# Fused cross-attention and FP4 FFN kernel: semaphore waits around the PSUM bank shared by the probability and key transposes

A Trainium2 kernel in raw Bass, reviewed for correctness before it was run.

## The reference

~~~python
import numpy as np
import jax
import jax.numpy as jnp
def _softmax(x, axis=-1):
    return jax.nn.softmax(x, axis=axis)
def _gelu(x):
    return jax.nn.gelu(x, approximate=True)
def _silu(x):
    return jax.nn.silu(x)
def _sigmoid(x):
    return jax.nn.sigmoid(x)
def _layernorm(x, axis=-1, eps=1e-05):
    m = jnp.mean(x, axis=axis, keepdims=True)
    v = jnp.var(x, axis=axis, keepdims=True)
    return (x - m) / jnp.sqrt(v + eps)
def _scatter_add(tgt, idx, src, axis=0):
    return tgt.at[idx].add(src)
def _segment_sum(src, seg, n):
    return jax.ops.segment_sum(src, seg, n)
kernel_name = 'mk_xattn_ffn_d1_seqx_r8_156796'
def setup_inputs(seed: int=0):
    np.random.seed(seed)
    _w = jnp.asarray
    def _rec_inputs():
        import jax
        import jax.numpy as jnp
        _rk = jax.random.key(seed)
        x = -0.0003929 + 0.9999 * jax.random.normal(jax.random.fold_in(_rk, 1), (8, 128, 256), jnp.float32)
        _lenS = 128 - jax.random.randint(jax.random.fold_in(_rk, 7), (8,), 0, max(1, 128 // 4) + 1, jnp.int32)
        _lenS2 = 128 - jax.random.randint(jax.random.fold_in(_rk, 8), (8,), 0, max(1, 128 // 4) + 1, jnp.int32)
        _ctx_1024P = jax.random.normal(jax.random.fold_in(_rk, 11), (8, 16, 128), jnp.float32)
        _ctx_1024c = jax.random.dirichlet(jax.random.fold_in(_rk, 511), 0.3 * jnp.ones((16,), jnp.float32), (8, 128))
        _ctx_1024t = jnp.einsum('bsk,bkd->bsd', _ctx_1024c, _ctx_1024P)
        _ctx_1024t = _ctx_1024t * jax.lax.rsqrt(jnp.mean(jnp.square(_ctx_1024t)) + 1e-12) * 0.953939
        ctx_1024 = 0.000227908 + 0.99994 * (_ctx_1024t + 0.3 * jax.random.normal(jax.random.fold_in(_rk, 611), (8, 128, 128), jnp.float32))
        return (x, ctx_1024)
    x, ctx_1024 = _rec_inputs()
    def _L0_xattn_setup():
        import jax, jax.numpy as jnp
        import numpy as np
        EPS = 1e-05
        def rmsnorm(x, g, eps=EPS):
            var = jnp.mean(jnp.square(x), axis=-1, keepdims=True)
            return x * jax.lax.rsqrt(var + eps) * g
        key = jax.random.key(seed)
        ks = jax.random.split(key, 8)
        B, Sq, Skv = (2, 512, 64)
        dim, cdim, H, D = (256, 128, 16, 128)
        inner = H * D
        s = lambda f: 1.0 / np.sqrt(f)
        return {'hidden_states': jax.random.normal(ks[0], (B, Sq, dim), jnp.float32), 'encoder_hidden_states': jax.random.normal(ks[1], (B, Skv, cdim), jnp.float32), 'Wq': jax.random.normal(ks[2], (dim, inner), jnp.float32) * s(dim), 'Wk': jax.random.normal(ks[3], (cdim, inner), jnp.float32) * s(cdim), 'Wv': jax.random.normal(ks[4], (cdim, inner), jnp.float32) * s(cdim), 'Wo': jax.random.normal(ks[5], (inner, dim), jnp.float32) * s(inner), 'gq': jnp.ones((D,), jnp.float32), 'gk': jnp.ones((D,), jnp.float32)}
    _L0_xattn_all = _L0_xattn_setup()
    _L0_xattn_in = {k: v for k, v in _L0_xattn_all.items() if k in ('Wq', 'Wk', 'Wv', 'Wo', 'gq', 'gk')}
    del _L0_xattn_all
    def _L0_ffn_setup():
        import jax, jax.numpy as jnp
        import numpy as np
        BLOCK_SIZE = 32
        HIDDEN_SIZE = 256
        MLP_DIM = 2048
        NVFP4_LUT = jnp.array([0.0, 0.5, 1.0, 1.5, 2.0, 3.0, 4.0, 6.0, 0.0, -0.5, -1.0, -1.5, -2.0, -3.0, -4.0, -6.0], dtype=jnp.float32)
        def dequant_nvfp4(W_packed, scales, block=BLOCK_SIZE):
            N = W_packed.shape[0]
            low = W_packed & 15
            high = W_packed >> 4 & 15
            idx = jnp.stack([low, high], axis=-1).reshape(N, -1)
            vals = NVFP4_LUT[idx]
            K = vals.shape[1]
            vals = vals.reshape(N, K // block, block) * scales[:, :, None]
            return vals.reshape(N, K)
        key = jax.random.key(seed)
        ks = jax.random.split(key, 7)
        x = jax.random.normal(ks[0], (4, 32, HIDDEN_SIZE), dtype=jnp.float32)
        gate_W_packed = jax.random.randint(ks[1], (MLP_DIM, HIDDEN_SIZE // 2), 0, 32, dtype=jnp.int32)
        gate_scales = jax.random.uniform(ks[2], (MLP_DIM, HIDDEN_SIZE // BLOCK_SIZE), dtype=jnp.float32) * 0.1 + 0.001
        up_W_packed = jax.random.randint(ks[3], (MLP_DIM, HIDDEN_SIZE // 2), 0, 32, dtype=jnp.int32)
        up_scales = jax.random.uniform(ks[4], (MLP_DIM, HIDDEN_SIZE // BLOCK_SIZE), dtype=jnp.float32) * 0.1 + 0.001
        down_W_packed = jax.random.randint(ks[5], (HIDDEN_SIZE, MLP_DIM // 2), 0, 32, dtype=jnp.int32)
        down_scales = jax.random.uniform(ks[6], (HIDDEN_SIZE, MLP_DIM // BLOCK_SIZE), dtype=jnp.float32) * 0.1 + 0.001
        return {'x': x, 'gate_W_packed': gate_W_packed, 'gate_scales': gate_scales, 'up_W_packed': up_W_packed, 'up_scales': up_scales, 'down_W_packed': down_W_packed, 'down_scales': down_scales}
    _L0_ffn_all = _L0_ffn_setup()
    _L0_ffn_in = {k: v for k, v in _L0_ffn_all.items() if k in ('gate_W_packed', 'gate_scales', 'up_W_packed', 'up_scales', 'down_W_packed', 'down_scales')}
    del _L0_ffn_all
    return {'x': x, 'ctx_1024': ctx_1024, 'L0_xattn_Wq': _L0_xattn_in['Wq'], 'L0_xattn_Wk': _L0_xattn_in['Wk'], 'L0_xattn_Wv': _L0_xattn_in['Wv'], 'L0_xattn_Wo': _L0_xattn_in['Wo'], 'L0_xattn_gq': _L0_xattn_in['gq'], 'L0_xattn_gk': _L0_xattn_in['gk'], 'L0_ffn_gate_W_packed': _L0_ffn_in['gate_W_packed'], 'L0_ffn_gate_scales': _L0_ffn_in['gate_scales'], 'L0_ffn_up_W_packed': _L0_ffn_in['up_W_packed'], 'L0_ffn_up_scales': _L0_ffn_in['up_scales'], 'L0_ffn_down_W_packed': _L0_ffn_in['down_W_packed'], 'L0_ffn_down_scales': _L0_ffn_in['down_scales']}
def reference(x, ctx_1024, L0_xattn_Wq, L0_xattn_Wk, L0_xattn_Wv, L0_xattn_Wo, L0_xattn_gq, L0_xattn_gk, L0_ffn_gate_W_packed, L0_ffn_gate_scales, L0_ffn_up_W_packed, L0_ffn_up_scales, L0_ffn_down_W_packed, L0_ffn_down_scales):
    import jax
    import jax.numpy as jnp
    def _L0_xattn_ref(hidden_states, encoder_hidden_states, Wq, Wk, Wv, Wo, gq, gk):
        import jax, jax.numpy as jnp
        import numpy as np
        EPS = 1e-05
        def rmsnorm(x, g, eps=EPS):
            var = jnp.mean(jnp.square(x), axis=-1, keepdims=True)
            return x * jax.lax.rsqrt(var + eps) * g
        B, Sq, _ = hidden_states.shape
        Skv = encoder_hidden_states.shape[1]
        D = gq.shape[0]
        H = Wq.shape[1] // D
        scale = 1.0 / np.sqrt(D)
        q = (hidden_states @ Wq).reshape(B, Sq, H, D)
        k = (encoder_hidden_states @ Wk).reshape(B, Skv, H, D)
        v = (encoder_hidden_states @ Wv).reshape(B, Skv, H, D)
        q = rmsnorm(q, gq)
        k = rmsnorm(k, gk)
        scores = jnp.einsum('bqhd,bkhd->bhqk', q, k) * scale
        attn = jax.nn.softmax(scores, axis=-1)
        out = jnp.einsum('bhqk,bkhd->bqhd', attn, v)
        out = out.reshape(B, Sq, H * D)
        return out @ Wo
    def _L0_ffn_ref(x, gate_W_packed, gate_scales, up_W_packed, up_scales, down_W_packed, down_scales):
        import jax, jax.numpy as jnp
        import numpy as np
        BLOCK_SIZE = 32
        HIDDEN_SIZE = 256
        MLP_DIM = 2048
        NVFP4_LUT = jnp.array([0.0, 0.5, 1.0, 1.5, 2.0, 3.0, 4.0, 6.0, 0.0, -0.5, -1.0, -1.5, -2.0, -3.0, -4.0, -6.0], dtype=jnp.float32)
        def dequant_nvfp4(W_packed, scales, block=BLOCK_SIZE):
            N = W_packed.shape[0]
            low = W_packed & 15
            high = W_packed >> 4 & 15
            idx = jnp.stack([low, high], axis=-1).reshape(N, -1)
            vals = NVFP4_LUT[idx]
            K = vals.shape[1]
            vals = vals.reshape(N, K // block, block) * scales[:, :, None]
            return vals.reshape(N, K)
        B, S, H = x.shape
        xt = x.reshape(B * S, H)
        Wg = dequant_nvfp4(gate_W_packed, gate_scales)
        Wu = dequant_nvfp4(up_W_packed, up_scales)
        Wd = dequant_nvfp4(down_W_packed, down_scales)
        gate = jnp.einsum('th,nh->tn', xt, Wg)
        up = jnp.einsum('th,nh->tn', xt, Wu)
        gelu = jnp.tanh(0.7978845608028654 * (gate + 0.044715 * gate ** 3)) * gate * 0.5 + gate * 0.5
        inter = gelu * up
        out = jnp.einsum('tn,hn->th', inter, Wd)
        return out.reshape(B, S, H)
    x = x + _L0_xattn_ref(_layernorm(x, axis=-1), ctx_1024, L0_xattn_Wq, L0_xattn_Wk, L0_xattn_Wv, L0_xattn_Wo, L0_xattn_gq, L0_xattn_gk)
    x = x + _L0_ffn_ref(_layernorm(x, axis=-1), L0_ffn_gate_W_packed, L0_ffn_gate_scales, L0_ffn_up_W_packed, L0_ffn_up_scales, L0_ffn_down_W_packed, L0_ffn_down_scales)
    return x
_drawn_inputs = setup_inputs
def setup_inputs(seed=0):
    import zlib
    import numpy as np
    out = dict(_drawn_inputs(seed))
    spreads = {'L0_xattn_gq': (1.0, 0.2), 'L0_xattn_gk': (1.0, 0.2)}
    factors = {}
    for name, (base, spread) in spreads.items():
        noise = np.random.default_rng([zlib.crc32(name.encode()), seed]).standard_normal(out[name].shape)
        drawn = base * np.exp(spread * noise) if base else spread * noise
        out[name] = jnp.asarray(drawn.astype(out[name].dtype))
    for name, factor in factors.items():
        out[name] = (out[name] * factor).astype(out[name].dtype)
    return out
~~~

## The kernel before

This version failed with a data race:

~~~text
PsumBankConflict: PSUM bank conflict (core 0): PE WRITE(bank2) and the earlier Activation READ(bank2) both use PSUM bank 2, partitions 0-31, and nothing orders them: the earlier instruction is Activation instruction #299 and engine PE is only synchronized with Activation instructions through #298. Two engines may not access one 2048-byte PSUM bank within the same 32-partition quadrant at the same time, reads included and whether or not their bytes overlap (here partitions 0-127 on Activation and 0-127 on PE): the bank is one single-ported RAM per partition and the hardware does not arbitrate. On trn2 the NEFF runs to completion and NRT reports TRAINIUM_NC_ERROR_TYPE_PSUM_COLLISION (NRT_EXEC_COMPLETED_WITH_ERR, code 1004), a colliding read can return corrupted data and a colliding Activation or DVE write is mostly dropped; measured for every pairing of a PE write, an Activation read or write and a DVE read or write in one block, clean across quadrants and across banks. Order the two with a semaphore wait, or put them on different banks. (neuron-cc's scheduler fences such pairs, in a pass concourse does not run; Tile serializes the accesses to each PSUM bank.)
Prior Instruction I-451 : ACT Activation wait:S[p_turned]>=29 out=[dt.float16@pt_ring_set:[[2048, 128], [1, 512]]] in=[dt.float32@bank2_set:[[512, 128], [1, 512]], 0, 1024, 0] func=ActivationFunctionType.Copy  update:S[pt_hi]++1
[cut]
~~~

~~~python
from contextlib import ExitStack
import concourse.bass as bass
from concourse import mybir
from concourse.alu_op_type import AluOpType as ALU
ACT = mybir.ActivationFunctionType
AX_X = mybir.AxisListType.X
F32 = mybir.dt.float32
F16 = mybir.dt.float16
BF16 = mybir.dt.bfloat16
I32 = mybir.dt.int32
U16 = mybir.dt.uint16
P = 128
B, T, DIM = 8, 128, 256
CD = 128
H, D = 16, 128
INNER = H * D
MLP = 2048
BLK = 32
KD = DIM // P
HG = 4
NG = H // HG
NS = B * NG
CH = MLP // (2 * P)
HT = 512
EPS = 1e-5
S_X = 2.0 ** 8
S_W = 2.0 ** 10
S_C = 2.0 ** 7
S_M = 2.0 ** 10
S_Q = 2.0 ** 6
S_K = 2.0 ** 8
S_P = 2.0 ** 10
S_U = 2.0 ** 7
S_F = 2.0 ** 5
S_I = 2.0 ** 3
FP4_BIAS = 2.0 ** 14
def part(view, n, shape):
    names = "abcd"[:len(shape)]
    sizes = dict(zip(names, shape))
    return view[:, 0:n].rearrange(f"p ({' '.join(names)}) -> p {' '.join(names)}", **sizes)
def need(eng, sem, value):
    if not isinstance(value, int) or value > 0:
        eng.wait_ge(sem, value)
def xattn_ffn(nc, x, ctx, ctx_t, wq, wk, wv_t, wo, gq, gk, packed, scales, out):
    with ExitStack() as stack:
        def sb(name, shape, dt):
            return stack.enter_context(nc.sbuf_tensor(name, shape, dt))
        def sem(name):
            return stack.enter_context(nc.semaphore(name))
        bank = [stack.enter_context(nc.psum_tensor(f"bank{i}", [P, 512], F32)) for i in range(8)]
        x_sb = sb("x_sb", [P, B, DIM], F32)
        xt_hi = sb("xt_hi", [P, KD, B * T], F16)
        xt_lo = sb("xt_lo", [P, KD, B * T], F16)
        wq_hi = sb("wq_hi", [P, KD, INNER], F16)
        wq_lo = sb("wq_lo", [P, KD, INNER], F16)
        wk_hi = sb("wk_hi", [P, INNER], F16)
        wk_lo = sb("wk_lo", [P, INNER], F16)
        ct_hi = sb("ct_hi", [P, B * T], F16)
        ct_lo = sb("ct_lo", [P, B * T], F16)
        cx_hi = sb("cx_hi", [P, B * CD], F16)
        cx_lo = sb("cx_lo", [P, B * CD], F16)
        m_hi = sb("m_hi", [P, H, DIM], F16)
        m_lo = sb("m_lo", [P, H, DIM], F16)
        ident = sb("ident", [P, P], F32)
        ones = sb("ones", [P, 1], F32)
        mhalf = sb("mhalf", [P, B], F32)
        gains = sb("gains", [P, 3], F32)
        NF = CH * 3 * DIM
        stage = sb("stage", [P, 2 * NF], F32)
        wq_f = part(stage[:, 0:4096], 4096, (KD, INNER))
        wk_f = stage[:, 4096:6144]
        wv_f = stage[:, 6144:8192]
        wo_f = stage[:, 8192:12288]
        codes = stage[:, 0:NF].bitcast(I32)
        scale_f = stage[:, NF:2 * NF]
        ffn = sb("ffn", [P, 4 * NF], F16)
        wf_hi = ffn[:, 0:2 * NF]
        wf_lo = ffn[:, 2 * NF:4 * NF]
        xn1 = ffn[:, 0:4096].bitcast(F32)
        ct_f = ffn[:, 4096:6144].bitcast(F32)
        cx_f = ffn[:, 6144:8192].bitcast(F32)
        wv_hi, wv_lo = ffn[:, 8192:10240], ffn[:, 10240:12288]
        wo_hi, wo_lo = ffn[:, 12288:16384], ffn[:, 16384:20480]
        q_ring = sb("q_ring", [P, 2, 4, 512], F16)
        k_ring = sb("k_ring", [P, 2, 4, 512], F16)
        u_ring = sb("u_ring", [P, 2, 2, 512], F16)
        pt_ring = sb("pt_ring", [P, 2, 2, 512], F16)
        q_sq = sb("q_sq", [P, 512], F32)
        k_sq = sb("k_sq", [P, HG, T], F32)
        kn = sb("kn", [P, 2, 512], F32)
        prob = sb("prob", [P, 2, 512], F32)
        pn = sb("pn", [P, 2, 512], F32)
        kms = sb("kms", [P, 4, HG], F32)
        kss = sb("kss", [P, 4, HG], F32)
        k_rstd = sb("k_rstd", [P, 4, HG], F32)
        qms = sb("qms", [P, 4, HG], F32)
        q_rstd = sb("q_rstd", [P, 4, HG], F32)
        top = sb("top", [P, 4, HG], F32)
        neg_top = sb("neg_top", [P, 4, HG], F32)
        den = sb("den", [P, 4, HG], F32)
        rden = sb("rden", [P, 4, HG], F32)
        stats = sb("stats", [P, B, 6], F32)
        mean_var = sb("mean_var", [P, B, 2], F32)
        var_eps = sb("var_eps", [P, B], F32)
        rstd = sb("rstd", [P, B], F32)
        def flat(ring):
            return ring[:, :, :, :].rearrange("p a b n -> p (a b n)")
        xn2 = flat(q_ring).bitcast(F32)
        mag = part(flat(k_ring)[:, 0:1536], 1536, (2, 768))
        sgn = part(flat(k_ring)[:, 1536:3072], 1536, (2, 768))
        code16 = flat(k_ring)[:, 3072:3840].bitcast(U16)
        sc_hi = flat(u_ring)[:, 0:768].bitcast(BF16)
        sc_lo = flat(u_ring)[:, 768:1536]
        y = kn[:, :, :].rearrange("p a n -> p (a n)")
        x_in = [sem(f"x_in{i}") for i in range(2)]
        W_NAMES = ("wq0", "wq1", "ct", "wk", "wv", "wo0", "wo1", "cx")
        w_in = {n: sem(f"{n}_in") for n in W_NAMES}
        gains_in, codes_in = sem("gains_in"), sem("codes_in")
        out_done = sem("out_done")
        const_done, gain_done = sem("const_done"), sem("gain_done")
        dve_self = sem("dve_self")
        pool_self = sem("pool_self")
        w_hi, w_lo = sem("w_hi"), sem("w_lo")
        ln_var, ln_rstd, ln_norm = sem("ln_var"), sem("ln_rstd"), sem("ln_norm")
        ln_turned, ln_hi, ln_lo = sem("ln_turned"), sem("ln_hi"), sem("ln_lo")
        m_prod, m_hi_done, m_lo_done = sem("m_prod"), sem("m_hi_done"), sem("m_lo_done")
        k_proj, k_turned, q_proj, q_sumsq = sem("k_proj"), sem("k_turned"), sem("q_proj"), sem("q_sumsq")
        scores, p_turned, mixed, out_proj = sem("scores"), sem("p_turned"), sem("mixed"), sem("out_proj")
        k_squared, kt_hi, q_squared = sem("k_squared"), sem("kt_hi"), sem("q_squared")
        exps, pt_hi = sem("exps"), sem("pt_hi")
        k_summed, k_meansq, k_normed, kt_lo = sem("k_summed"), sem("k_meansq"), sem("k_normed"), sem("kt_lo")
        q_meansq, q_lo, topped, neg_topped = sem("q_meansq"), sem("q_lo"), sem("topped"), sem("neg_topped")
        rden_done, pt_lo, u_hi, u_lo = sem("rden_done"), sem("pt_lo"), sem("u_hi"), sem("u_lo")
        residual = sem("residual")
        k_rstd_done, q_rstd_done, p_normed = sem("k_rstd_done"), sem("q_rstd_done"), sem("p_normed")
        sc_hi_done, decoded = sem("sc_hi_done"), sem("decoded")
        gate_up, gelued, hidden, h_hi, h_lo = (sem(n) for n in ("gate_up", "gelued", "hidden", "h_hi", "h_lo"))
        down, y_done = sem("down"), sem("y_done")
        splits = [
            ("wq0", wq_f[:, 0, :], wq_hi[:, 0, :], wq_lo[:, 0, :], S_W),
            ("wq1", wq_f[:, 1, :], wq_hi[:, 1, :], wq_lo[:, 1, :], S_W),
            ("ct", ct_f, ct_hi[:, :], ct_lo[:, :], S_C),
            ("wk", wk_f, wk_hi[:, :], wk_lo[:, :], S_W),
            ("wv", wv_f, wv_hi, wv_lo, S_W),
            ("wo0", wo_f[:, 0:2048], wo_hi[:, 0:2048], wo_lo[:, 0:2048], S_W),
            ("wo1", wo_f[:, 2048:4096], wo_hi[:, 2048:4096], wo_lo[:, 2048:4096], S_W),
            ("cx", cx_f, cx_hi[:, :], cx_lo[:, :], S_C),
        ]
        MG = H // 2
        def valid(b, off):
            return not isinstance(b, int) or 0 <= NG * b + off < NS
        def steps(eng, step):
            for s in range(-3, NG):
                step(s // NG, s % NG)
            with eng.Fori(1, B - 1) as b:
                for g in range(NG):
                    step(b, g)
            for s in range(NS - NG, NS + 4):
                step(s // NG, s % NG)
        def chunks(eng, chunk):
            chunk(0, 0, True)
            with eng.Fori(1, CH - 1) as c:
                chunk(0, c, True)
            chunk(0, CH - 1, False)
            chunk(1, 0, False)
            with eng.Fori(1, CH) as c:
                chunk(1, c, False)
        block = stack.enter_context(nc.Block())
        @block.sync
        def _(sp):
            x_v = x.rearrange("(b t) n -> t b n", t=T)
            for i in range(2):
                sp.dma_start(x_sb[:, 4 * i:4 * i + 4, :], x_v[:, 4 * i:4 * i + 4, :]).then_inc(x_in[i], 16)
            sp.dma_start(wq_f[:, 0, :], wq[0:P, :]).then_inc(w_in["wq0"], 16)
            sp.dma_start(wq_f[:, 1, :], wq[P:2 * P, :]).then_inc(w_in["wq1"], 16)
            sp.dma_start(ct_f, ctx_t).then_inc(w_in["ct"], 16)
            sp.dma_start(wk_f, wk).then_inc(w_in["wk"], 16)
            sp.dma_start(wv_f, wv_t).then_inc(w_in["wv"], 16)
            wo_v = wo.rearrange("(h d) n -> d h n", d=D)
            for i in range(2):
                sp.dma_start(part(wo_f[:, 2048 * i:2048 * i + 2048], 2048, (8, DIM)),
                             wo_v[:, 8 * i:8 * i + 8, :]).then_inc(w_in[f"wo{i}"], 16)
            sp.dma_start(part(cx_f, 1024, (B, CD)), ctx.rearrange("(b t) c -> t b c", t=T)).then_inc(w_in["cx"], 16)
            sp.wait_ge(w_lo, len(splits))
            sp.dma_start(codes, packed).then_inc(codes_in, 16)
            for i in range(8):
                sp.dma_start(scale_f[16 * i:16 * i + 16, :],
                             scales[i:i + 1, :].broadcast_to([16, NF])).then_inc(codes_in, 16)
            out_v = out.rearrange("(b t) n -> t b n", t=T)
            for half in range(2):
                for i in range(4):
                    sp.wait_ge(y_done, 4 * half + i + 1)
                    sp.dma_start(out_v[:, 4 * half + i, :], y[:, DIM * i:DIM * i + DIM]).then_inc(out_done, 16)
            sp.wait_ge(out_done, 16 * B)
        @block.gpsimd
        def _(pool):
            nc.gpsimd.memset(ident[:, :], 0.0).then_inc(pool_self, 1)
            nc.gpsimd.memset(mhalf[:, :], -0.5).then_inc(pool_self, 1)
            nc.gpsimd.memset(ones[:, :], 1.0).then_inc(pool_self, 1)
            pool.wait_ge(pool_self, 3)
            nc.gpsimd.affine_select(out=ident[:, :], in_=ident[:, :], compare_op=ALU.not_equal, fill=1.0,
                                    base=0, pattern=[[-1, P]], channel_multiplier=1).then_inc(const_done, 1)
            def layer_norm(n):
                pool.wait_ge(ln_var, n)
                nc.gpsimd.tensor_tensor(rstd[:, :], var_eps[:, :], mhalf[:, :], ALU.pow).then_inc(ln_rstd, 1)
            layer_norm(1)
            def step(b, g):
                s = NG * b + g
                if valid(b, g - 1):
                    j, i, q = s - 1, (g - 1) % 2, (g - 1) % 4
                    need(pool, rden_done, j + 1)
                    need(pool, p_turned, j - 1)
                    nc.gpsimd.tensor_tensor(
                        pn[:, i, :].rearrange("p (h k) -> p h k", h=HG),
                        prob[:, i, :].rearrange("p (h k) -> p h k", h=HG),
                        rden[:, q, :].unsqueeze(2).broadcast_to([P, HG, T]), ALU.mult).then_inc(p_normed, 1)
                if valid(b, g + 1):
                    need(pool, q_meansq, s + 2)
                    nc.gpsimd.tensor_tensor(q_rstd[:, (g + 1) % 4, :], qms[:, (g + 1) % 4, :],
                                            mhalf[:, 0:HG], ALU.pow).then_inc(q_rstd_done, 1)
                if valid(b, g + 3):
                    need(pool, k_meansq, s + 4)
                    nc.gpsimd.tensor_tensor(k_rstd[:, (g + 3) % 4, :], kms[:, (g + 3) % 4, :],
                                            mhalf[:, 0:HG], ALU.pow).then_inc(k_rstd_done, 1)
            steps(pool, step)
            layer_norm(2)
        @block.scalar
        def _(act):
            act.dma_start(gains[:, 0:1], gq).then_inc(gains_in, 16)
            act.dma_start(gains[:, 1:2], gk).then_inc(gains_in, 16)
            def split(n):
                name, src, hi, lo, scale = splits[n]
                act.wait_ge(w_in[name], 16)
                nc.scalar.activation(hi, src, ACT.Copy, scale=scale).then_inc(w_hi, 1)
            def layer_norm(n):
                for i in range(4):
                    act.wait_ge(ln_turned, 4 * n + i + 1)
                    nc.scalar.activation(xt_hi[:, :, 256 * i:256 * i + 256],
                                         bank[i][:, :].rearrange("p (k t) -> p k t", k=KD),
                                         ACT.Copy, scale=S_X).then_inc(ln_hi, 1)
            for n in range(4):
                split(n)
            layer_norm(0)
            for n in range(4, len(splits)):
                split(n)
            for i in range(MG):
                act.wait_ge(m_prod, i + 1)
                nc.scalar.activation(m_hi[:, 2 * i:2 * i + 2, :],
                                     bank[4 + i % 4][:, :].rearrange("p (h n) -> p h n", h=2),
                                     ACT.Copy, scale=S_M / S_W ** 2).then_inc(m_hi_done, 1)
            act.wait_ge(gain_done, 1)
            def step(b, g):
                s = NG * b + g
                if valid(b, g - 2):
                    need(act, p_turned, s - 1)
                    nc.scalar.activation(pt_ring[:, 0, (g - 2) % 2, :], bank[2][:, :], ACT.Copy,
                                         scale=S_P).then_inc(pt_hi, 1)
                if valid(b, g):
                    need(act, neg_topped, s + 1)
                    need(act, p_normed, s - 1)
                    for i in range(HG):
                        ins = nc.scalar.activation(prob[:, g % 2, T * i:T * i + T],
                                                   bank[g % 2][:, T * i:T * i + T], ACT.Exp,
                                                   scale=q_rstd[:, g, i:i + 1], bias=neg_top[:, g, i:i + 1],
                                                   accum_out=den[:, g, i:i + 1])
                    ins.then_inc(exps, 1)
                if valid(b, g + 3):
                    need(act, k_proj, s + 4)
                    need(act, k_summed, s + 3)
                    nc.scalar.activation(k_sq[:, :, :].rearrange("p h d -> p (h d)"), bank[4][:, :],
                                         ACT.Square, scale=1.0 / (S_W * S_C)).then_inc(k_squared, 1)
                if valid(b, g + 2):
                    need(act, q_proj, s + 3)
                    nc.scalar.activation(q_ring[:, 0, (g + 2) % 4, :], bank[5][:, :], ACT.Copy,
                                         scale=gains[:, 2:3])
                    nc.scalar.activation(q_sq[:, :], bank[5][:, :], ACT.Square,
                                         scale=1.0 / (S_W * S_X)).then_inc(q_squared, 1)
                    need(act, k_turned, s + 3)
                    nc.scalar.activation(k_ring[:, 0, (g + 2) % 4, :], bank[2][:, :], ACT.Copy,
                                         scale=S_K).then_inc(kt_hi, 1)
            steps(act, step)
            layer_norm(1)
            def scale_hi(c):
                nc.scalar.activation(sc_hi, scale_f[:, bass.ds(c * 768, 768)], ACT.Copy,
                                     scale=S_F * FP4_BIAS).then_inc(sc_hi_done, 1)
            act.wait_ge(codes_in, 16 * 9)
            scale_hi(0)
            def chunk(half, c, decode):
                if decode:
                    need(act, decoded, c + 1)
                    scale_hi(c + 1)
                for i in range(2):
                    u = 2 * (CH * half + c) + i
                    need(act, gate_up, u + 1)
                    need(act, hidden, u - 1)
                    nc.scalar.activation(prob[:, i, :], bank[i][:, :], ACT.Gelu_apprx_tanh,
                                         scale=1.0 / (S_F * S_X)).then_inc(gelued, 1)
                    need(act, hidden, u + 1)
                    need(act, down, u - 1)
                    nc.scalar.activation(pt_ring[:, 0, i, :], pn[:, i, :], ACT.Copy).then_inc(h_hi, 1)
            chunks(act, chunk)
        @block.vector
        def _(dve):
            link_n = [0]
            def link(ins):
                link_n[0] += 1
                ins.then_inc(dve_self, 1)
                dve.wait_ge(dve_self, link_n[0])
            def layer_norm(n, xn):
                for i in range(B):
                    if n == 0 and i % 4 == 0:
                        dve.wait_ge(x_in[i // 4], 16)
                    ins = nc.vector.bn_stats(stats[:, i, :], x_sb[:, i, :])
                link(ins)
                for i in range(B):
                    ins = nc.vector.bn_aggr(mean_var[:, i, :], stats[:, i, :])
                link(ins)
                nc.vector.tensor_scalar(var_eps[:, :], mean_var[:, :, 1], EPS, None, ALU.add).then_inc(ln_var, 1)
                dve.wait_ge(ln_rstd, n + 1)
                for i in range(B):
                    nc.vector.tensor_scalar(xn[:, DIM * i:DIM * i + DIM], x_sb[:, i, :], mean_var[:, i, 0:1],
                                            rstd[:, i:i + 1], ALU.subtract, ALU.mult).then_inc(ln_norm, 1)
            def layer_norm_lo(n):
                for i in range(4):
                    dve.wait_ge(ln_hi, 4 * n + i + 1)
                    nc.vector.scalar_tensor_tensor(
                        out=xt_lo[:, :, 256 * i:256 * i + 256],
                        in0=bank[i][:, :].rearrange("p (k t) -> p k t", k=KD), scalar=S_X,
                        in1=xt_hi[:, :, 256 * i:256 * i + 256],
                        op0=ALU.mult, op1=ALU.subtract).then_inc(ln_lo, 1)
            def split(n):
                name, src, hi, lo, scale = splits[n]
                dve.wait_ge(w_hi, n + 1)
                nc.vector.scalar_tensor_tensor(out=lo, in0=src, scalar=scale, in1=hi, op0=ALU.mult,
                                               op1=ALU.subtract).then_inc(w_lo, 1)
            layer_norm(0, xn1)
            split(0)
            split(1)
            layer_norm_lo(0)
            for n in range(2, len(splits)):
                split(n)
            dve.wait_ge(gains_in, 32)
            nc.vector.scalar_tensor_tensor(out=gains[:, 2:3], in0=gains[:, 0:1], scalar=S_Q / (S_W * S_X),
                                           in1=gains[:, 1:2], op0=ALU.mult, op1=ALU.mult).then_inc(gain_done, 1)
            for i in range(MG):
                dve.wait_ge(m_hi_done, i + 1)
                nc.vector.scalar_tensor_tensor(
                    out=m_lo[:, 2 * i:2 * i + 2, :], in0=bank[4 + i % 4][:, :].rearrange("p (h n) -> p h n", h=2),
                    scalar=S_M / S_W ** 2, in1=m_hi[:, 2 * i:2 * i + 2, :], op0=ALU.mult,
                    op1=ALU.subtract).then_inc(m_lo_done, 1)
            q_c2 = (float(D) ** -0.5 / (S_Q * S_K)) ** 2
            k_c2 = (1.0 / (S_W * S_C)) ** 2
            def step(b, g):
                s = NG * b + g
                if valid(b, g):
                    need(dve, scores, s + 1)
                    nc.vector.reduce_max(top[:, g, :], bank[g % 2][:, :].rearrange("p (h k) -> p h k", h=HG),
                                         AX_X).then_inc(topped, 1)
                if valid(b, g - 1):
                    need(dve, exps, s)
                    nc.vector.reciprocal(rden[:, (g - 1) % 4, :], den[:, (g - 1) % 4, :]).then_inc(rden_done, 1)
                if valid(b, g):
                    need(dve, topped, s + 1)
                    need(dve, q_rstd_done, s + 1)
                    nc.vector.scalar_tensor_tensor(out=neg_top[:, g, :], in0=top[:, g, :], scalar=-1.0,
                                                   in1=q_rstd[:, g, :], op0=ALU.mult,
                                                   op1=ALU.mult).then_inc(neg_topped, 1)
                if valid(b, g - 2):
                    need(dve, pt_hi, s - 1)
                    i = (g - 2) % 2
                    nc.vector.scalar_tensor_tensor(out=pt_ring[:, 1, i, :], in0=bank[2][:, :], scalar=S_P,
                                                   in1=pt_ring[:, 0, i, :], op0=ALU.mult,
                                                   op1=ALU.subtract).then_inc(pt_lo, 1)
                if valid(b, g + 1):
                    need(dve, q_sumsq, s + 2)
                    nc.vector.tensor_scalar(qms[:, (g + 1) % 4, :], bank[7][:, 0:HG], 1.0 / (D * q_c2),
                                            EPS / q_c2, ALU.mult, ALU.add).then_inc(q_meansq, 1)
                if valid(b, g + 2):
                    need(dve, k_rstd_done, s + 3)
                    need(dve, k_turned, s + 1)
                    nc.vector.tensor_tensor(
                        kn[:, g % 2, :].rearrange("p (h d) -> p h d", h=HG),
                        bank[4][:, :].rearrange("p (h d) -> p h d", h=HG),
                        k_rstd[:, (g + 2) % 4, :].unsqueeze(2).broadcast_to([P, HG, D]),
                        ALU.mult).then_inc(k_normed, 1)
                if valid(b, g - 3):
                    i = (g - 3) % 2
                    need(dve, mixed, s - 2)
                    nc.vector.tensor_scalar(u_ring[:, 0, i, :], bank[3][:, :], S_U / (S_C * S_P), None,
                                            ALU.mult).then_inc(u_hi, 1)
                if valid(b, g + 3):
                    need(dve, k_squared, s + 4)
                    nc.vector.reduce_sum(kss[:, (g + 3) % 4, :], k_sq[:, :, :], AX_X).then_inc(k_summed, 1)
                if valid(b, g - 3):
                    need(dve, u_hi, s - 2)
                    nc.vector.scalar_tensor_tensor(out=u_ring[:, 1, i, :], in0=bank[3][:, :],
                                                   scalar=S_U / (S_C * S_P), in1=u_ring[:, 0, i, :],
                                                   op0=ALU.mult, op1=ALU.subtract).then_inc(u_lo, 1)
                if valid(b, g + 3):
                    need(dve, k_summed, s + 4)
                    nc.vector.tensor_scalar(kms[:, (g + 3) % 4, :], kss[:, (g + 3) % 4, :], 1.0 / (D * k_c2),
                                            EPS / k_c2, ALU.mult, ALU.add).then_inc(k_meansq, 1)
                if valid(b, g + 2):
                    i = (g + 2) % 4
                    need(dve, q_squared, s + 3)
                    nc.vector.scalar_tensor_tensor(out=q_ring[:, 1, i, :], in0=bank[5][:, :],
                                                   scalar=gains[:, 2:3], in1=q_ring[:, 0, i, :],
                                                   op0=ALU.mult, op1=ALU.subtract).then_inc(q_lo, 1)
                    need(dve, kt_hi, s + 3)
                    nc.vector.scalar_tensor_tensor(out=k_ring[:, 1, i, :], in0=bank[2][:, :], scalar=S_K,
                                                   in1=k_ring[:, 0, i, :], op0=ALU.mult,
                                                   op1=ALU.subtract).then_inc(kt_lo, 1)
                if g == 3 and valid(b, g - 4):
                    need(dve, out_proj, s - 3)
                    nc.vector.scalar_tensor_tensor(out=x_sb[:, b - 1, :], in0=bank[6][:, 0:DIM],
                                                   scalar=1.0 / (S_M * S_U), in1=x_sb[:, b - 1, :],
                                                   op0=ALU.mult, op1=ALU.add).then_inc(residual, 1)
            steps(dve, step)
            dve.wait_ge(residual, B)
            layer_norm(1, xn2)
            layer_norm_lo(1)
            def decode(c, n):
                def after(k, ins):
                    ins.then_inc(dve_self, 1)
                    dve.wait_ge(dve_self, n + k)
                low = codes[:, bass.ds(c * 768, 768)].bitcast(U16).rearrange("p (n two) -> p n two", two=2)
                after(1, nc.vector.tensor_copy(code16, low[:, :, 0]))
                mag_u, sgn_u = mag.bitcast(U16), sgn.bitcast(U16)
                nc.vector.tensor_scalar(mag_u[:, 0, :], code16, 0x07, 9, ALU.bitwise_and, ALU.logical_shift_left)
                nc.vector.tensor_scalar(sgn_u[:, 0, :], code16, 0x08, 12, ALU.bitwise_and, ALU.logical_shift_left)
                nc.vector.tensor_scalar(mag_u[:, 1, :], code16, 0x70, 5, ALU.bitwise_and, ALU.logical_shift_left)
                after(2, nc.vector.tensor_scalar(sgn_u[:, 1, :], code16, 0x80, 8, ALU.bitwise_and,
                                                 ALU.logical_shift_left))
                nc.vector.tensor_tensor(mag_u, mag_u, sgn_u, ALU.bitwise_or)
                need(dve, sc_hi_done, c + 1)
                after(3, nc.vector.scalar_tensor_tensor(out=sc_lo, in0=scale_f[:, bass.ds(c * 768, 768)],
                                                        scalar=S_F * FP4_BIAS, in1=sc_hi, op0=ALU.mult,
                                                        op1=ALU.subtract))
                for w, sc in ((wf_hi, sc_hi), (wf_lo, sc_lo)):
                    dst = w[:, bass.ds(c * 1536, 1536)].rearrange("p (two n) -> p two n", two=2)
                    ins = nc.vector.tensor_tensor(dst, mag, sc.unsqueeze(1).broadcast_to([P, 2, 768]), ALU.mult)
                ins.then_inc(decoded, 1)
            links = link_n[0]
            decode(0, links)
            def chunk(half, c, with_decode):
                for i in range(2):
                    u = 2 * (CH * half + c) + i
                    need(dve, gelued, u + 1)
                    nc.vector.scalar_tensor_tensor(out=pn[:, i, :], in0=bank[2 + i][:, :],
                                                   scalar=S_I / (S_F * S_X), in1=prob[:, i, :],
                                                   op0=ALU.mult, op1=ALU.mult).then_inc(hidden, 1)
                    if i == 0 and with_decode:
                        decode(c + 1, links + 3 * (c + 1))
                    need(dve, h_hi, u + 1)
                    nc.vector.tensor_tensor(pt_ring[:, 1, i, :], pn[:, i, :], pt_ring[:, 0, i, :],
                                            ALU.subtract).then_inc(h_lo, 1)
            def finish(half):
                for i in range(4):
                    dve.wait_ge(down, 2 * CH * (half + 1))
                    if half:
                        dve.wait_ge(out_done, 16 * (i + 1))
                    nc.vector.scalar_tensor_tensor(out=y[:, DIM * i:DIM * i + DIM], in0=bank[4 + i][:, 0:DIM],
                                                   scalar=1.0 / (S_F * S_I), in1=x_sb[:, 4 * half + i, :],
                                                   op0=ALU.mult, op1=ALU.add).then_inc(y_done, 1)
            chunk(0, 0, True)
            with dve.Fori(1, CH - 1) as c:
                chunk(0, c, True)
            chunk(0, CH - 1, False)
            finish(0)
            with dve.Fori(0, CH) as c:
                chunk(1, c, False)
            finish(1)
        @block.tensor
        def _(pe):
            def three(dst, a, b, first=True, last=True):
                (a_hi, a_lo), (b_hi, b_lo) = a, b
                nc.tensor.matmul(dst, a_hi, b_hi, start=first, stop=False)
                nc.tensor.matmul(dst, a_hi, b_lo, start=False, stop=False)
                return nc.tensor.matmul(dst, a_lo, b_hi, start=False, stop=last)
            def layer_norm(n, xn, step):
                for i in range(4):
                    pe.wait_ge(ln_norm, B * n + 2 * i + 2)
                    for k in range(KD):
                        for t in range(2):
                            row = xn[:, DIM * (2 * i + t):DIM * (2 * i + t) + DIM]
                            src = row[:, P * k:P * k + P] if step == 1 else \
                                row.rearrange("p (f two) -> p two f", two=2)[:, k, :]
                            ins = nc.tensor.transpose(bank[i][:, P * (2 * k + t):P * (2 * k + t) + P], src,
                                                      ident[:, :])
                    ins.then_inc(ln_turned, 1)
            pe.wait_ge(const_done, 1)
            layer_norm(0, xn1, 1)
            pe.wait_ge(w_lo, len(splits))
            for i in range(MG):
                if i >= 4:
                    pe.wait_ge(m_lo_done, i - 3)
                for t in range(2):
                    h = 2 * i + t
                    ins = three(bank[4 + i % 4][:, DIM * t:DIM * t + DIM],
                                (wv_hi[:, CD * h:CD * h + CD], wv_lo[:, CD * h:CD * h + CD]),
                                (wo_hi[:, DIM * h:DIM * h + DIM], wo_lo[:, DIM * h:DIM * h + DIM]))
                ins.then_inc(m_prod, 1)
            pe.wait_ge(m_lo_done, MG)
            pe.wait_ge(ln_lo, 4)
            def step(b, g):
                s = NG * b + g
                if valid(b, g):
                    need(pe, q_lo, s + 1)
                    need(pe, kt_lo, s + 1)
                    need(pe, exps, s - 1)
                    for i in range(HG):
                        c = slice(T * i, T * i + T)
                        ins = three(bank[g % 2][:, c], (q_ring[:, 0, g, c], q_ring[:, 1, g, c]),
                                    (k_ring[:, 0, g, c], k_ring[:, 1, g, c]))
                    ins.then_inc(scores, 1)
                if valid(b, g - 2):
                    need(pe, p_normed, s - 1)
                    if valid(b, g + 1):
                        need(pe, kt_lo, s + 2)
                    for i in range(HG):
                        c = slice(T * i, T * i + T)
                        ins = nc.tensor.transpose(bank[2][:, c], pn[:, (g - 2) % 2, c], ident[:, :])
                    ins.then_inc(p_turned, 1)
                if valid(b, g + 1):
                    need(pe, q_squared, s + 2)
                    need(pe, q_meansq, s + 1)
                    for i in range(HG):
                        ins = nc.tensor.matmul(bank[7][:, i:i + 1], q_sq[:, T * i:T * i + T], ones[:, :],
                                               start=True, stop=True)
                    ins.then_inc(q_sumsq, 1)
                if valid(b, g - 3):
                    need(pe, pt_lo, s - 2)
                    need(pe, u_lo, s - 3)
                    bb = b + (g - 3) // NG
                    c = bass.ds(bb * CD, CD)
                    i = (g - 3) % 2
                    three(bank[3][:, :], (cx_hi[:, c], cx_lo[:, c]),
                          (pt_ring[:, 0, i, :], pt_ring[:, 1, i, :])).then_inc(mixed, 1)
                if valid(b, g + 3):
                    need(pe, k_normed, s + 3)
                    bb, gg = b + (g + 3) // NG, (g + 3) % NG
                    c = bass.ds(bb * T, T)
                    w = slice(512 * gg, 512 * gg + 512)
                    three(bank[4][:, :], (ct_hi[:, c], ct_lo[:, c]),
                          (wk_hi[:, w], wk_lo[:, w])).then_inc(k_proj, 1)
                if valid(b, g + 2):
                    need(pe, q_lo, s + 2)
                    bb, gg = b + (g + 2) // NG, (g + 2) % NG
                    c = bass.ds(bb * T, T)
                    for i in range(HG):
                        w = slice(D * (HG * gg + i), D * (HG * gg + i) + D)
                        for k in range(KD):
                            ins = three(bank[5][:, T * i:T * i + T], (wq_hi[:, k, w], wq_lo[:, k, w]),
                                        (xt_hi[:, k, c], xt_lo[:, k, c]), k == 0, k == KD - 1)
                    ins.then_inc(q_proj, 1)
                    need(pe, k_normed, s + 3)
                    if valid(b, g - 2):
                        need(pe, pt_lo, s - 1)
                    for i in range(HG):
                        c = slice(T * i, T * i + T)
                        ins = nc.tensor.transpose(bank[2][:, c], kn[:, g % 2, c], ident[:, :])
                    ins.then_inc(k_turned, 1)
                if valid(b, g - 4):
                    need(pe, u_lo, s - 3)
                    if g == 0:
                        need(pe, residual, b - 1)
                    for i in range(HG):
                        c = slice(T * i, T * i + T)
                        ins = three(bank[6][:, 0:DIM], (u_ring[:, 0, g % 2, c], u_ring[:, 1, g % 2, c]),
                                    (m_hi[:, HG * g + i, :], m_lo[:, HG * g + i, :]),
                                    g == 0 and i == 0, g == NG - 1 and i == HG - 1)
                    ins.then_inc(out_proj, 1)
            steps(pe, step)
            layer_norm(1, xn2, 2)
            pe.wait_ge(ln_lo, 8)
            def gate_up_proj(half, c, i):
                u = 2 * (CH * half + c) + i
                need(pe, hidden, u - 1)
                for mat in range(2):
                    for k in range(KD):
                        w = bass.ds(c * 1536 + (768 * k + 256 * mat + P * i), P)
                        t = slice(HT * half, HT * half + HT)
                        ins = three(bank[2 * mat + i][:, :], (wf_hi[:, w], wf_lo[:, w]),
                                    (xt_hi[:, k, t], xt_lo[:, k, t]), k == 0, k == KD - 1)
                ins.then_inc(gate_up, 1)
            def down_proj(half, c, i, first=False, last=False):
                u = 2 * (CH * half + c) + i
                need(pe, h_lo, u + 1)
                w = bass.ds(c * 1536 + (768 * i + 512), DIM)
                for t in range(4):
                    a = slice(P * t, P * t + P)
                    ins = three(bank[4 + t][:, 0:DIM], (pt_ring[:, 0, i, a], pt_ring[:, 1, i, a]),
                                (wf_hi[:, w], wf_lo[:, w]), first, last)
                ins.then_inc(down, 1)
            for half in range(2):
                if half:
                    pe.wait_ge(y_done, 4)
                need(pe, decoded, 1)
                gate_up_proj(half, 0, 0)
                gate_up_proj(half, 0, 1)
                down_proj(half, 0, 0, first=True)
                with pe.Fori(1, CH) as c:
                    if half == 0:
                        need(pe, decoded, c + 1)
                    gate_up_proj(half, c, 0)
                    down_proj(half, c - 1, 1)
                    gate_up_proj(half, c, 1)
                    down_proj(half, c, 0)
                down_proj(half, CH - 1, 1, last=True)
def kernel(**inputs):
    import numpy as np
    import concourse.bacc as bacc
    from concourse.bass_utils import run_bass_kernel_spmd
    a = {n: np.asarray(v) for n, v in inputs.items()}
    def columns(w):
        return w.T.reshape(w.shape[1], CH, P, 2).transpose(0, 1, 3, 2).reshape(w.shape[1], CH, 2 * P)
    dp, ds = a["L0_ffn_down_W_packed"], a["L0_ffn_down_scales"]
    down_codes = dp.T.reshape(CH, P, DIM).transpose(1, 0, 2)
    down_scales = ds.T.reshape(CH, 2 * P // BLK, DIM).transpose(1, 0, 2)
    codes = np.stack([columns(a["L0_ffn_gate_W_packed"]), columns(a["L0_ffn_up_W_packed"]), down_codes], axis=2)
    scales = np.stack([columns(a["L0_ffn_gate_scales"]), columns(a["L0_ffn_up_scales"]), down_scales], axis=2)
    arrays = {
        "x": a["x"].reshape(B * T, DIM),
        "ctx": a["ctx_1024"].reshape(B * T, CD),
        "ctx_t": a["ctx_1024"].reshape(B * T, CD).T,
        "wq": a["L0_xattn_Wq"],
        "wk": a["L0_xattn_Wk"],
        "wv_t": a["L0_xattn_Wv"].reshape(CD, H, D).transpose(2, 1, 0).reshape(D, H * CD),
        "wo": a["L0_xattn_Wo"],
        "gq": a["L0_xattn_gq"].reshape(D, 1),
        "gk": a["L0_xattn_gk"].reshape(D, 1),
        "packed": codes.reshape(P, CH * 3 * DIM),
        "scales": scales.reshape(8, CH * 3 * DIM),
    }
    arrays = {n: np.ascontiguousarray(v) for n, v in arrays.items()}
    nc = bacc.Bacc("TRN2", target_bir_lowering=False, num_devices=1)
    args = [nc.dram_tensor(n, v.shape, mybir.dt.from_np(v.dtype), kind="ExternalInput").ap()
            for n, v in arrays.items()]
    out = nc.dram_tensor("out", (B * T, DIM), F32, kind="ExternalOutput").ap()
    xattn_ffn(nc, *args, out)
    r = run_bass_kernel_spmd(nc, [arrays], core_ids=[0])
    return r.results[0]["out"].reshape(B, T, DIM)
~~~

## The change

The kernel runs layer norm, RMS-normed cross-attention and an NVFP4 gated FFN on one core, with hand-placed semaphores and fp16 high/low operand pairs. Its 32 attention tiles go through a software pipeline in which PSUM bank 2 takes the transposed probabilities of tile s-2 and then the transposed keys of tile s+2. The change completes the hand-over of that bank at the two ends of the pipeline. Where no key transpose precedes, the probability transpose waits for the previous `pt_lo`. Where no probability transpose precedes, the key transpose waits for the previous `kt_lo`.

~~~diff
--- before.py
+++ after.py
@@ -516,8 +516,10 @@
                 if valid(b, g - 2):
                     need(pe, p_normed, s - 1)
                     if valid(b, g + 1):
                         need(pe, kt_lo, s + 2)
+                    else:
+                        need(pe, pt_lo, s - 2)
                     for i in range(HG):
                         c = slice(T * i, T * i + T)
                         ins = nc.tensor.transpose(bank[2][:, c], pn[:, (g - 2) % 2, c], ident[:, :])
                     ins.then_inc(p_turned, 1)
@@ -555,8 +557,10 @@
                     ins.then_inc(q_proj, 1)
                     need(pe, k_normed, s + 3)
                     if valid(b, g - 2):
                         need(pe, pt_lo, s - 1)
+                    else:
+                        need(pe, kt_lo, s + 2)
                     for i in range(HG):
                         c = slice(T * i, T * i + T)
                         ins = nc.tensor.transpose(bank[2][:, c], kn[:, g % 2, c], ident[:, :])
                     ins.then_inc(k_turned, 1)
~~~

## The check

The check is the build for the chip, then a run in the instruction-level simulator with its race detector on. The run must end, and the outputs must be finite and agree with the reference within bounds. The ways it can end:

A. it passes
B. a data race: two accesses to the same memory (SBUF, PSUM or DRAM) that nothing orders, a PSUM bank conflict among them
C. a semaphore race: a wait that different increments can meet, or an increment or clear that is not ordered with a wait and can change what the wait sees
D. deadlock or hang: instructions wait on each other for ever, whether the build finds the cycle, the simulator stops, or the run times out
E. NaN or inf turns up in an output or on the way
F. wrong values: finite, but they differ from the reference by more than the check allows
G. a read of memory that was never written or still holds another tile's data, or an access out of bounds
H. the build refuses the kernel: no space, an operand or instruction that the hardware rules do not allow, or a check of the builder such as low-precision accumulation
I. the chip stops the program with an error

## The review, before the run

**Bank 2, the changed area.** Let P(s) and K(s) be the two transposes of step s. P runs for s = 2..33 and K for s = -2..29.
- For s ≤ 30, P(s) follows K(s-1) and waits `kt_lo` ≥ s+2, which is the count after tile s+1.
- P(31), P(32) and P(33) follow P(s-1) directly. The new `need(pe, pt_lo, s - 2)` asks for 29, 30 and 31, and tile s-3 makes the count exactly s-2.
- `pt_lo` follows DVE's wait on `pt_hi`, so the ACT read is covered too. This closes the reported conflict at `p_turned>=29`.
- K(-1), K(0) and K(1) now wait `kt_lo` ≥ 1, 2 and 3. `k_normed` ≥ s+3 already implied this, because DVE runs in order.

**Deadlock from the new waits.** P(32) needs DVE's step-31 `pt_lo`. That needs `scores` ≥ 32 (the first PE item of step 31), `exps` ≥ 31 and `pt_hi` ≥ 30, all produced earlier. P(31) and P(33) work the same way. No cycle.

**Rest of the pipeline tail.**
- Banks 0 and 1 wait `exps` ≥ s-1.
- Bank 3 waits `u_lo` ≥ s-3.
- Bank 6 waits `residual` ≥ b-1.
- The last `residual` comes at s = 35 with `out_proj` ≥ 32.
- The second layer norm reuses banks 0–3 and `q_ring` behind `ln_norm`. DVE reaches that after `exps`, `pt_hi` and `out_proj` have all reached 32.

**FFN loops.**
- `gate_up` waits `hidden` ≥ u-1, the gelu waits the same, and `h_hi` waits `down` ≥ u-1. All are right for two slots.
- `links` is 4, and each `decode` adds 3 to `dve_self`, so `links + 3 * (c + 1)` matches.
- `sc_hi` is rewritten only after `decoded` ≥ c+1.
- Banks 4–7 are reused after `y_done` ≥ 4.

**Place of least trust: `codes`.** SP loads it with `sp.dma_start(codes, packed).then_inc(codes_in, 16)`. The only wait on that semaphore in the kernel is ACT's `act.wait_ge(codes_in, 16 * 9)`, which comes after ACT's `layer_norm(1)`. DVE's first reader is `after(1, nc.vector.tensor_copy(code16, low[:, :, 0]))` in `decode(0, links)`.

Before that copy, DVE's latest news from ACT is `ln_hi` ≥ 8. ACT raises it before it waits on `codes_in`. DVE's `need(dve, sc_hi_done, c + 1)` would carry the DMA's completion, but it stands after the copy and the four mask/shift instructions. Up to that copy, Pool and PE do not learn of `codes_in`, and after the load SP raises nothing for DVE.

So the DMA write of `stage[:, 0:NF]` and the DVE read of columns 0..767 are unordered. In time the load probably landed during attention, so the values would likely be right. A detector that follows synchronisation, as the earlier message does ("only synchronized … through"), should still object. The earlier run stopped at step 31 and never reached this code. Later decodes are safe, because DVE has by then seen `sc_hi_done`. `scale_f` is safe because it is read after that wait.

**Second doubt.** `finish(1)` waits `out_done` ≥ 16, 32, 48 while four output DMAs share that semaphore without being ordered by completion. The Trainium skill's "DMA: Bandwidth & Descriptors" page says two DMAs in flight on one semaphore can fill each other's count. This is a real ambiguity, but it comes much later than `decode(0)`.

**Layouts and numerics.**
- Even/odd features match the low/high nibbles through `row.rearrange("p (f two) -> p two f", two=2)`.
- MLP index c·256+2p+i agrees between `columns` and `down_codes`, and the 16-partition scale blocks agree.
- Shifting FP4 bits by 9 gives value·2^-14 in fp16, and `FP4_BIAS` restores it.
- mag·sc_hi needs about 10 significand bits and fits fp16.
- The largest scaled weight is about 19, so nothing overflows.
- `q_c2` and `k_c2` carry the scales correctly.

**Shapes and space.** The earlier version built and ran to step 31, and the change adds only waits.

Chances: A 13%, B 75%, C 6%, D 2%, E 1%, F 2%, G 0.5%, H 0.3%, I 0.2%.

Forecast: B

## The result

The version failed with a data race.

~~~text
RaceCondition: Single-core race (core 0)
READ(stage) without proper synchronization with prior op WRITE(stage) that updates codes_in to 16, but this READ only waited on codes_in >= 0. The prior op is SDMA packets on HWDGE queue of SP (qSPDynamicHW) engines 0,1,2,3,4,5,6,7,8,9,10,11,12,13,14,15 (#10 on engine 0).
Prior Instruction I-63 :  SP DMACopy wait:S[w_lo]>=8 out=[dt.int32@stage_set:[[12288, 128], [1, 6144]]] in=[dt.int32@packed_set:[[6144, 128], [1, 6144]]] queue=qSPDynamicHW mode=Copy oob_is_err=True cce_op=AluOpType.bypass single_packet=False ant_dge_precooked=True  update:S[codes_in]+=16
Current Instruction I-1044 : DVE TensorCopy out=[dt.uint16@k_ring_set+3072:[[4096, 128], [1, 768]]] in=[dt.uint16@stage_set:[[24576, 128], [2, 768]]]  update:S[dve_self]++1
~~~

## The repair

A later version passed the same check. Against the failing version:

~~~diff
--- before.py
+++ after.py
@@ -440,6 +440,7 @@
                     dst = w[:, bass.ds(c * 1536, 1536)].rearrange("p (two n) -> p two n", two=2)
                     ins = nc.vector.tensor_tensor(dst, mag, sc.unsqueeze(1).broadcast_to([P, 2, 768]), ALU.mult)
                 ins.then_inc(decoded, 1)
+            dve.wait_ge(codes_in, 16 * 9)
             links = link_n[0]
             decode(0, links)
             def chunk(half, c, with_decode):
@@ -458,7 +459,7 @@
                 for i in range(4):
                     dve.wait_ge(down, 2 * CH * (half + 1))
                     if half:
-                        dve.wait_ge(out_done, 16 * (i + 1))
+                        dve.wait_ge(out_done, 16 * 4)
                     nc.vector.scalar_tensor_tensor(out=y[:, DIM * i:DIM * i + DIM], in0=bank[4 + i][:, 0:DIM],
                                                    scalar=1.0 / (S_F * S_I), in1=x_sb[:, 4 * half + i, :],
                                                    op0=ALU.mult, op1=ALU.add).then_inc(y_done, 1)
~~~

## Which parts matter

Each of these was run through the same check:

- only the part of the repair at lines 443 to 443 (from `links = link_n[0]`) of the failing version: failed with a semaphore race ("SemaphoreRace: DVE (I-1192) waits for semaphore $112 out_done >= 16, which can be met by SP (I-73) (incremented it to 16) and also by SP (I-79) (incremented it to 64): on hardware the wait may pass after either.")
- only the part of the repair at lines 461 to 461 (from `dve.wait_ge(out_done, 16 * (i + 1))`) of the failing version: failed with a data race, as before

## Why

**The fault.** The packed FP4 codes are loaded by SP: `sp.dma_start(codes, packed).then_inc(codes_in, 16)`. The only wait on `codes_in` in the failing version is on ACT: `act.wait_ge(codes_in, 16 * 9)`. DVE reads `codes` first in `decode(0, links)`, with `after(1, nc.vector.tensor_copy(code16, low[:, :, 0]))`. No wait on DVE before that copy carries the end of the load.

**How the message comes about.**
- The prior op writes `[6144, 128]`-pitched `packed` into `stage` after `S[w_lo]>=8` and brings `codes_in` to 16. It is the first of nine DMAs on that semaphore. The eight scale loads bring it to 144.
- The reader is a DVE TensorCopy of 768 uint16 elements at step 2 from the start of `stage` into `k_ring` at 3072. That is `code16` with column offset 0, so it is the copy of `decode(0, links)`. The other calls use `decode(c + 1, ...)` and start at column 768 or later.
- Before the copy, DVE's last wait on ACT is `dve.wait_ge(ln_hi, 4 * n + i + 1)`, which ends at 8. ACT raises those counts inside `layer_norm(1)`, before its own wait on `codes_in`.
- The signal that would carry the load to DVE is `sc_hi_done`, which ACT raises after waiting for 144. DVE waits for it with `need(dve, sc_hi_done, c + 1)`, after the copy, the four mask-and-shift instructions and the OR.

So at the copy DVE is known to have seen `codes_in >= 0`, as the tool says. The load itself waits for DVE, since DVE's `split` instructions raise `w_lo`. That orders the load after DVE's old reads of `stage`. It does not order DVE's new read after the load.

**The repair.** `dve.wait_ge(codes_in, 16 * 9)` before `links = link_n[0]` cures this fault. It waits for the full total of nine DMAs, so no subset of them can meet it, and every later decode follows it in DVE order. The run with only this line no longer reports the data race. It fails with a semaphore race on `out_done` instead.

**The second line** is a different fault that the first had hidden. Eight output DMAs share `out_done`, and in `finish(1)` `dve.wait_ge(out_done, 16 * (i + 1))` tries to tell the first four apart at 16, 32, 48 and 64. The tool says the wait for 16 can be met by SP I-73 or by SP I-79. The Trainium skill's "DMA: Bandwidth & Descriptors" page explains why: increments of DMAs in flight on one semaphore mix. Waiting for `16 * 4` already at `i` = 0 requires all four. A fifth cannot help, because SP issues it only after `y_done` reaches 5, which DVE raises after that first wait. It is therefore a real ordering. Alone, it leaves the data race as before.

**The reviewed change.** The new `pt_lo` and `kt_lo` waits have nothing to do with this race. The reported bank 2 conflict did not return, and the passing version keeps both waits. Whether the `kt_lo` wait in the second `else` is needed at all was not run.

**Not settled.** No run shows whether the copy would have read old bytes. Moving the `sc_hi_done` wait ahead of the copy should also order `decode(0, links)` through ACT; not run.

## On a chip

It could do harm if the load were late. DVE would take the low halves of old `wq` floats from `stage` as FP4 codes, and the masks would turn them into finite wrong weights, which nothing in the kernel checks for. The Trainium skill's "DMA: Bandwidth & Descriptors" page says that only the full completion count shows the data has landed. By the code the load is released before the attention loop and read after it, so it would probably be in place, but nothing shown measures this.

## The review in hindsight

The review was right in letter and in place. The deciding step was to list every wait on the semaphore of one DMA and compare that with every engine that reads its destination: "The only wait on that semaphore in the kernel is ACT's". It then looked for an indirect path and placed it against program order. `ln_hi` is raised before ACT's wait, and `sc_hi_done` is awaited after the copy. The tool names exactly that copy and that DMA.

It also used the reach of the earlier run well. That run stopped in the attention pipeline, so its silence about the FFN part proved nothing.

Its second doubt, the shared `out_done`, was also correct. The run with only the `codes_in` wait failed with that semaphore race. The review ranked it second because it comes later in the program, and that order is what the runs show.

## What to carry to other kernels

For each DMA into a reused buffer, list all engines that read it and find for each one a wait, direct or through another engine, that stands before its first read. A wait on one engine does nothing for another until a later signal passes it on, and that signal must be awaited ahead of the read. When a run stops at an early race, the code after it is untested: here a data race hid behind a PSUM bank conflict, and a semaphore race behind the data race. Where several DMAs in flight share a semaphore, a count below their total does not tell which of them has landed; when waiting for the total, check also that no further DMA on that semaphore can help to meet the wait.
